# Block 0 masking moved from a Vector add to an identity matmul on TensorE, with ScalarE evacuating the score banks

A Trainium2 kernel in raw Bass, reviewed for correctness before it was run.

## The reference

~~~python
import numpy as np
import jax
import jax.numpy as jnp
def _softmax(x, axis=-1):
    return jax.nn.softmax(x, axis=axis)
def _gelu(x):
    return jax.nn.gelu(x, approximate=True)
def _silu(x):
    return jax.nn.silu(x)
def _sigmoid(x):
    return jax.nn.sigmoid(x)
def _layernorm(x, axis=-1, eps=1e-05):
    m = jnp.mean(x, axis=axis, keepdims=True)
    v = jnp.var(x, axis=axis, keepdims=True)
    return (x - m) / jnp.sqrt(v + eps)
def _scatter_add(tgt, idx, src, axis=0):
    return tgt.at[idx].add(src)
def _segment_sum(src, seg, n):
    return jax.ops.segment_sum(src, seg, n)
kernel_name = 'mk_adj_ffn_d1_adj_r2_e92dcb'
def setup_inputs(seed: int=0):
    np.random.seed(seed)
    _w = jnp.asarray
    def _rec_inputs():
        import jax
        import jax.numpy as jnp
        _gk = jax.random.key(seed)
        x = -1.394e-06 + 0.9999 * jax.random.normal(jax.random.fold_in(_gk, 1), (4096, 256), jnp.float32)
        _w = (1.0 + jnp.arange(4096, dtype=jnp.float32)) ** (-0.5)
        _w = _w / _w.mean()
        _pij = jnp.clip(0.000976562 * _w[:, None] * _w[None, :], 0.0, 1.0)
        _a = jax.random.uniform(jax.random.fold_in(_gk, 2), (4096, 4096)) < _pij
        _a = jnp.logical_or(_a, jnp.eye(4096, dtype=bool))
        adj = _a
        return (x, adj)
    x, adj = _rec_inputs()
    def _L0_gnn_setup():
        import jax, jax.numpy as jnp
        import numpy as np
        import math
        N = 4096
        D_IN = 256
        LOCAL_D = 256
        GLOBAL_D = 256
        key = jax.random.key(seed)
        ks = jax.random.split(key, 16)
        s = 1.0 / math.sqrt(D_IN)
        adj = jax.random.bernoulli(ks[0], 0.01, (N, N))
        adj = adj | jnp.eye(N, dtype=bool)
        return {'adj_matrix': adj, 'x': jax.random.normal(ks[1], (N, D_IN), jnp.float32), 'masked_x': jax.random.normal(ks[2], (N, D_IN), jnp.float32), 'Wlq': jax.random.normal(ks[3], (D_IN, LOCAL_D), jnp.float32) * s, 'Wlk': jax.random.normal(ks[4], (D_IN, LOCAL_D), jnp.float32) * s, 'Wlv': jax.random.normal(ks[5], (D_IN, D_IN), jnp.float32) * s, 'blv': jax.random.normal(ks[6], (D_IN,), jnp.float32) * 0.01, 'Wgq': jax.random.normal(ks[7], (D_IN, GLOBAL_D), jnp.float32) * s, 'Wgk': jax.random.normal(ks[8], (D_IN, GLOBAL_D), jnp.float32) * s, 'Wgv': jax.random.normal(ks[9], (D_IN, D_IN), jnp.float32) * s, 'bgv': jax.random.normal(ks[10], (D_IN,), jnp.float32) * 0.01, 'Wes': jax.random.normal(ks[11], (D_IN, 1), jnp.float32) * s, 'Wev': jax.random.normal(ks[12], (D_IN, D_IN), jnp.float32) * s, 'bev': jax.random.normal(ks[13], (D_IN,), jnp.float32) * 0.01}
    _L0_gnn_all = _L0_gnn_setup()
    _L0_gnn_in = {k: v for k, v in _L0_gnn_all.items() if k in ('masked_x', 'Wlq', 'Wlk', 'Wlv', 'blv', 'Wgq', 'Wgk', 'Wgv', 'bgv', 'Wes', 'Wev', 'bev')}
    del _L0_gnn_all
    def _L0_ffn_setup():
        import jax, jax.numpy as jnp
        import numpy as np
        MICRO_BATCHES = 2
        TOP_K = 2
        D = 256
        E = 8
        B, S = (8, 4096)
        key = jax.random.key(seed)
        ks = jax.random.split(key, 12)
        s = 0.02
        return {'x': jax.random.normal(ks[0], (B, S, D), dtype=jnp.float32), 'ln_g': jnp.ones((D,), jnp.float32), 'ln_b': jnp.zeros((D,), jnp.float32), 'attn_w': jax.random.normal(ks[1], (D, D), jnp.float32) * s, 'attn_b': jnp.zeros((D,), jnp.float32), 'gate_w': jax.random.normal(ks[2], (E, D), jnp.float32) * s, 'fc1_w': jax.random.normal(ks[3], (E, 4 * D, D), jnp.float32) * s, 'fc1_b': jnp.zeros((E, 4 * D), jnp.float32), 'fc2_w': jax.random.normal(ks[4], (E, D, 4 * D), jnp.float32) * s, 'fc2_b': jnp.zeros((E, D), jnp.float32), 'next_w': jax.random.normal(ks[5], (D, D), jnp.float32) * s, 'next_b': jnp.zeros((D,), jnp.float32)}
    _L0_ffn_all = _L0_ffn_setup()
    _L0_ffn_in = {k: v for k, v in _L0_ffn_all.items() if k in ('ln_g', 'ln_b', 'attn_w', 'attn_b', 'gate_w', 'fc1_w', 'fc1_b', 'fc2_w', 'fc2_b', 'next_w', 'next_b')}
    del _L0_ffn_all
    return {'x': x, 'adj': adj, 'L0_gnn_masked_x': _L0_gnn_in['masked_x'], 'L0_gnn_Wlq': _L0_gnn_in['Wlq'], 'L0_gnn_Wlk': _L0_gnn_in['Wlk'], 'L0_gnn_Wlv': _L0_gnn_in['Wlv'], 'L0_gnn_blv': _L0_gnn_in['blv'], 'L0_gnn_Wgq': _L0_gnn_in['Wgq'], 'L0_gnn_Wgk': _L0_gnn_in['Wgk'], 'L0_gnn_Wgv': _L0_gnn_in['Wgv'], 'L0_gnn_bgv': _L0_gnn_in['bgv'], 'L0_gnn_Wes': _L0_gnn_in['Wes'], 'L0_gnn_Wev': _L0_gnn_in['Wev'], 'L0_gnn_bev': _L0_gnn_in['bev'], 'L0_ffn_ln_g': _L0_ffn_in['ln_g'], 'L0_ffn_ln_b': _L0_ffn_in['ln_b'], 'L0_ffn_attn_w': _L0_ffn_in['attn_w'], 'L0_ffn_attn_b': _L0_ffn_in['attn_b'], 'L0_ffn_gate_w': _L0_ffn_in['gate_w'], 'L0_ffn_fc1_w': _L0_ffn_in['fc1_w'], 'L0_ffn_fc1_b': _L0_ffn_in['fc1_b'], 'L0_ffn_fc2_w': _L0_ffn_in['fc2_w'], 'L0_ffn_fc2_b': _L0_ffn_in['fc2_b'], 'L0_ffn_next_w': _L0_ffn_in['next_w'], 'L0_ffn_next_b': _L0_ffn_in['next_b']}
def reference(x, adj, L0_gnn_masked_x, L0_gnn_Wlq, L0_gnn_Wlk, L0_gnn_Wlv, L0_gnn_blv, L0_gnn_Wgq, L0_gnn_Wgk, L0_gnn_Wgv, L0_gnn_bgv, L0_gnn_Wes, L0_gnn_Wev, L0_gnn_bev, L0_ffn_ln_g, L0_ffn_ln_b, L0_ffn_attn_w, L0_ffn_attn_b, L0_ffn_gate_w, L0_ffn_fc1_w, L0_ffn_fc1_b, L0_ffn_fc2_w, L0_ffn_fc2_b, L0_ffn_next_w, L0_ffn_next_b):
    import jax
    import jax.numpy as jnp
    def _L0_gnn_ref(adj_matrix, x, masked_x, Wlq, Wlk, Wlv, blv, Wgq, Wgk, Wgv, bgv, Wes, Wev, bev):
        import jax, jax.numpy as jnp
        import numpy as np
        import math
        N = 4096
        D_IN = 256
        LOCAL_D = 256
        GLOBAL_D = 256
        scale = 1.0 / math.sqrt(D_IN)
        x_bar = jnp.mean(x, axis=0, keepdims=True)
        lQ = masked_x @ Wlq
        lK = x @ Wlk
        lV = x @ Wlv + blv
        gQ = masked_x @ Wgq
        gK = x_bar @ Wgk
        gV = x_bar @ Wgv + bgv
        es = masked_x @ Wes
        eV = masked_x @ Wev + bev
        local_scores = lQ @ lK.T * scale
        local_scores = jnp.where(adj_matrix, local_scores, jnp.float32(-1000000000.0))
        global_scores = gQ @ gK.T * scale
        max_score = jnp.maximum(jnp.max(local_scores, axis=1, keepdims=True), jnp.maximum(global_scores, es))
        le = jnp.exp(local_scores - max_score)
        ge = jnp.exp(global_scores - max_score)
        ee = jnp.exp(es - max_score)
        denom = jnp.sum(le, axis=-1, keepdims=True) + ge + ee
        res = le / denom @ lV + ge / denom * gV + ee / denom * eV
        x_recon = jnp.maximum(res, masked_x)
        return x_recon
    def _L0_ffn_ref(x, ln_g, ln_b, attn_w, attn_b, gate_w, fc1_w, fc1_b, fc2_w, fc2_b, next_w, next_b):
        import jax, jax.numpy as jnp
        import numpy as np
        MICRO_BATCHES = 2
        TOP_K = 2
        D = 256
        E = 8
        B, S = (8, 4096)
        b, s, d = x.shape
        xf = x.reshape(b * s, d)
        mu = jnp.mean(xf, axis=-1, keepdims=True)
        var = jnp.var(xf, axis=-1, keepdims=True)
        normed = (xf - mu) / jnp.sqrt(var + 1e-05) * ln_g + ln_b
        x_attn = normed @ attn_w.T + attn_b + xf
        logits = x_attn @ gate_w.T
        _scores, _indices = jax.lax.top_k(logits, TOP_K)
        e = fc1_w.shape[0]
        t = b * s // (MICRO_BATCHES * e)
        tok = x_attn.reshape(MICRO_BATCHES, e, t, d)
        h = jnp.einsum('meti,ehi->meth', tok, fc1_w) + fc1_b[None, :, None, :]
        h = jax.nn.gelu(h, approximate=False)
        y = jnp.einsum('meth,edh->metd', h, fc2_w) + fc2_b[None, :, None, :]
        yf = y.reshape(b * s, d)
        out = jax.nn.gelu(yf @ next_w.T + next_b, approximate=False)
        return out.reshape(b, s, d)
    x = x + _L0_gnn_ref(adj, _layernorm(x, axis=-1), L0_gnn_masked_x, L0_gnn_Wlq, L0_gnn_Wlk, L0_gnn_Wlv, L0_gnn_blv, L0_gnn_Wgq, L0_gnn_Wgk, L0_gnn_Wgv, L0_gnn_bgv, L0_gnn_Wes, L0_gnn_Wev, L0_gnn_bev)
    x = x + _L0_ffn_ref(_layernorm(x, axis=-1)[None], L0_ffn_ln_g, L0_ffn_ln_b, L0_ffn_attn_w, L0_ffn_attn_b, L0_ffn_gate_w, L0_ffn_fc1_w, L0_ffn_fc1_b, L0_ffn_fc2_w, L0_ffn_fc2_b, L0_ffn_next_w, L0_ffn_next_b)[0]
    return x
_drawn_inputs = setup_inputs
def setup_inputs(seed=0):
    import zlib
    import numpy as np
    out = dict(_drawn_inputs(seed))
    spreads = {'L0_ffn_ln_g': (1.0, 0.6),
     'L0_ffn_ln_b': (0.0, 0.8),
     'L0_ffn_attn_b': (0.0, 0.8),
     'L0_ffn_fc1_b': (0.0, 0.8),
     'L0_ffn_fc2_b': (0.0, 0.639),
     'L0_ffn_next_b': (0.0, 0.665)}
    factors = {'L0_gnn_blv': 8.0,
     'L0_gnn_Wgq': 8.0,
     'L0_gnn_Wgk': 8.0,
     'L0_gnn_Wgv': 32.986,
     'L0_gnn_bgv': 50.249,
     'L0_gnn_bev': 50.219,
     'L0_ffn_attn_w': 8.0,
     'L0_ffn_fc1_w': 3.826,
     'L0_ffn_fc2_w': 3.6,
     'L0_ffn_next_w': 2.821}
    for name, (base, spread) in spreads.items():
        noise = np.random.default_rng([zlib.crc32(name.encode()), seed]).standard_normal(out[name].shape)
        drawn = base * np.exp(spread * noise) if base else spread * noise
        out[name] = jnp.asarray(drawn.astype(out[name].dtype))
    for name, factor in factors.items():
        out[name] = (out[name] * factor).astype(out[name].dtype)
    return out
~~~

## The kernel before

This version passed the check below.

Parts that the change does not touch are left out, as marked.

~~~python
import concourse.bass as bass
from concourse import mybir
from contextlib import ExitStack
fp32 = mybir.dt.float32
fp32r = mybir.dt.float32r
uint8 = mybir.dt.uint8
ALU = mybir.AluOpType
ACT = mybir.ActivationFunctionType
AX = mybir.AxisListType
N, D, E, HID = 4096, 256, 8, 1024
P = 128
KD = D // P
NT = N // P
CH = 512
TG = CH // P
NG = N // CH
HB = HID // P
RUN = 2 * P
SCALE = 1.0 / 16.0
MASKED = -1.0e9 / SCALE
EPS = 1e-5
WLV, WEV, WATT, WNEXT = range(4)
BLOCKS = E
KT = NT
TILES = BLOCKS * KT
LEAD = 5
LAG = KT + LEAD
SLOTS = 37
AHEAD = 2
LASTS = KT - 1
VRING = 3
LATE = 7
PAIRS = TILES // 2
def wait(engine, semaphore, value):
    if isinstance(value, int) and value <= 0:
        return
    engine.wait_ge(semaphore, value)
def split_product(nc, out, lhs, rhs, start=True, stop=True):
    pairs = [(lh, rh, k, len(lhs)) for k, (lh, rh) in enumerate(zip(lhs, rhs))]
    for (l_hi, l_lo), (r_hi, r_lo), k, n in pairs:
# ... lines 41 to 44 left out
def gnn_moe_kernel(nc, x, mx, mxT, adj, wlqT, wlkT, wgkT, wgqT, wgv, bgv, wes, wlv, blv, wev, bev,
                   ln_g, ln_b, attn_wT, attn_b, next_wT, next_b, b1, b2, wffn, out):
    def scratch(name, shape, dt=fp32):
        return nc.dram_tensor(name, shape, dt, kind="Internal").ap()
# ... lines 49 to 57 left out
    with ctx:
        def sb(name, shape, dt=fp32):
            return ctx.enter_context(nc.sbuf_tensor(name, shape, dt))
# ... lines 61 to 74 left out
        def ps(stack, name, shape=(P, CH)):
            return stack.enter_context(nc.psum_tensor(name, list(shape), fp32))
        def sem(name):
            return ctx.enter_context(nc.semaphore(name))
# ... lines 79 to 93 left out
        slots_at = nc.sbuf_base
        SLOT = CH * 4
        rings_at = slots_at + SLOTS * SLOT
        scores = nc.alloc_sbuf_tensor_at("scores", [P, SLOTS, CH], fp32, offset=slots_at)
        rings = region(rings_at, nc.sbuf_usable_end)
        qw_hi = rings("qw_hi", [P, KD, D], fp32r)
        qw_lo = rings("qw_lo", [P, KD, D], fp32r)
        q_at = rings_at + 2 * SLOT
        q_lo = rings("q_lo", [P, 2, KD, CH], fp32r)
        q_hi = rings("q_hi", [P, 2, KD, CH], fp32r)
        adj8 = rings("adj8", [P, 2, 4 * CH], uint8)
        bias = rings("bias", [P, 2, CH])
        mxt = rings("mxt", [P, D])
        gv_b = rings("gv_b", [P, D])
        bev_b = rings("bev_b", [P, D])
        flow_at = q_at + 8 * SLOT + 4 * CH * 2 + 2 * SLOT + 3 * D * 4
        p_hi = rings("p_hi", [P, 3, CH], fp32r)
        p_all = rings("p_all", [P, 2, CH])
        p_lo = rings("p_lo", [P, 2, CH], fp32r)
        p_late = nc.alloc_sbuf_tensor_at("p_late", [P, LATE, CH], fp32r, offset=flow_at)
        low_scores = nc.alloc_sbuf_tensor_at("low_scores", [P, SLOTS, CH], fp32r, offset=slots_at)
        v_in = rings("v_in", [P, VRING, 2, 2 * D], fp32r)
        uT_at = flow_at + 13 * SLOT
        uT = rings("uT", [P, KD, CH])
        uT_low = nc.alloc_sbuf_tensor_at("uT_low", [P, KD, CH], fp32r, offset=uT_at)
# ... lines 119 to 164 left out
        tops = region(uT_at, uT_at + 2 * SLOT)
        wlv0_b = tops("wlv0_b", [P, D])
        blv_row = tops("blv_row", [1, D])
        xbar_c = tops("xbar_c", [P, KD, P])
        ones = tops("ones", [P, P])
        share = tops("share", [P, P])
        before = region(flow_at, uT_at)
        mg_lo = before("mg_lo", [P, KD, CH], fp32r)
        mg_raw = nc.alloc_sbuf_tensor_at("mg_raw", [P, KD, CH], fp32, offset=flow_at)
        mx0 = nc.alloc_sbuf_tensor_at("mx0", [P, TG, D], fp32, offset=flow_at)
        mg_hi = before("mg_hi", [P, KD, CH], fp32r)
        vst = before("vst", [P, 2, TG, 2 * D], fp32r)
        def masked_parts(n):
            return (mg_raw, mg_hi, mg_lo) if n < 2 else (m_raw, m_hi, m_lo)
        x_in = [sem(f"x_in{i}") for i in range(2)]
        m_loaded = sem("m_loaded")
        wq_loaded, wg_loaded, w_loaded, rows_loaded, wlv_loaded = (
            sem(n) for n in ("wq_loaded", "wg_loaded", "w_loaded", "rows_loaded", "wlv_loaded"))
        ident_ready, consts_ready, ones_ready = sem("ident_ready"), sem("consts_ready"), sem("ones_ready")
        stats_done, mv_ready, veps_ready, rstd_ready, ln_ready = (
            sem(n) for n in ("stats_done", "mv_ready", "veps_ready", "rstd_ready", "ln_ready"))
        nmr_ready, vhi_ready, vlo_ready, tr_done, thi_ready, tlo_ready = (
            sem(n) for n in ("nmr_ready", "vhi_ready", "vlo_ready", "tr_done", "thi_ready", "tlo_ready"))
        v_stored = [sem(f"v_stored{i}") for i in range(2)]
        mhi_ready, mlo_ready, mlo_0_ready, q_done = (sem(n) for n in ("mhi_ready", "mlo_ready", "mlo_0_ready", "q_done"))
# ... lines 190 to 207 left out
        def load_adjacency(sp, g):
            sp.dma_start(adj8[:, g % 2], adj[g // (KT // 4), g % (KT // 4)]).then_inc(adj_in[g % 2], 16)
        def load_values(sp, i):
            home, loaded, _ = values_at(i)
            sp.dma_start(home.bitcast(fp32), v_dram[2 * i % KT:2 * i % KT + 2].rearrange("t p c -> p t c")).then_inc(loaded, 16)
        def load_masked_rows(sp, n, j):
            row = j // 2 * (N // 2) + n * RUN + j % 2 * P
            sp.dma_start(mxt[:, :], mx[row:row + P]).then_inc(mx_loaded, 16)
        s_ps = [ps(ctx, f"s_ps{i}") for i in range(3)]
        u_ps = [ps(ctx, f"u_ps{k}") for k in range(KD)]
        kept_ps = ps(ctx, "kept_ps")
        mb_ps = ps(ctx, "mb_ps")
        mt_ps = ps(ctx, "mt_ps")
        tr_ps, q_ps = u_ps, [mb_ps, mt_ps]
        qw_ps, gw_ps, attc_ps = s_ps
        def query_bank(n, m):
            return q_ps[m] if n < 2 else mt_ps
        score_done, bias_ready, masked, kept, centred = (
            sem(n) for n in ("score_done", "bias_ready", "masked", "kept", "centred"))
        phi_ready, pall_ready, plo_ready, pv_done = (sem(n) for n in ("phi_ready", "pall_ready", "plo_ready", "pv_done"))
        late_low_ready = sem("late_low_ready")
        turned, local_ready, top_ready, spread_ready, spread_done = (
            sem(n) for n in ("turned", "local_ready", "top_ready", "spread_ready", "spread_done"))
        extra_dotted, extra_topped, gap_ready, extra_exped = (
            sem(n) for n in ("extra_dotted", "extra_topped", "gap_ready", "extra_exped"))
        u0_copied, u1_copied, uhigh_ready, ulow_ready, u_stored = (
            sem(n) for n in ("u0_copied", "u1_copied", "uhigh_ready", "ulow_ready", "u_stored"))
        row_stored, sums_loaded, gsum_ready, den_ready, coef_ready, coef_stored = (
            sem(n) for n in ("row_stored", "sums_loaded", "gsum_ready", "den_ready", "coef_ready", "coef_stored"))
        STEPS = TILES + LAG
        def ends_block(t):
            x = t - LAG
            return x // KT - 1 if x >= KT and x % KT == 0 else None
# ... lines 241 to 245 left out
        LAST = TILES - KT
        IN_HIGH = PAIRS - 13
        IN_LOW = IN_HIGH + HB // 2
        AGAIN = IN_LOW + HB // 2
# ... lines 250 to 272 left out
        LATE_SLOTS = (2, 0, 3, 5, 4, 1, 6)
# ... lines 274 to 298 left out
        HR = 4
        WLEFT = 3
# ... lines 301 to 362 left out
        with nc.Block() as block:
            @block.sync
            def _(sp):
# ... lines 366 to 411 left out
                def first_loads(i):
                    if i == -5:
                        sp.wait_ge(score_done, TILES)
                        sp.wait_ge(masked, TILES)
                        load_turned(0)
                        sp.dma_start(uT_hi[:, :, :].bitcast(fp32), uhi_dram[0]).then_inc(u_loaded, 16)
# ... lines 418 to 462 left out
                def group(g):
# ... lines 464 to 471 left out
                    if g + 2 < NG:
                        sp.wait_ge(ln_ready, g + 1)
                        load_x(g + 2)
                    if g > 0:
# ... lines 476 to 481 left out
                    if 0 < g < NG:
                        sp.wait_ge(bias_ready, 4 * g)
                        load_adjacency(sp, g + 1)
                    if g == 4:
                        sp.wait_ge(wlo_ready, 4)
                        sp.dma_start(whi_dram, w_high[:, :, :, :].bitcast(fp32)).then_inc(w_stored, 16)
                        sp.dma_start(wlo_dram, w_low[:, :, :, :].bitcast(fp32)).then_inc(w_stored, 16)
                    if g == 5:
                        sp.dma_start(wes_b[:, :], wes.partition_broadcast(P)).then_inc(wes_loaded, 16)
# ... lines 491 to 501 left out
                load_x(1)
                sp.dma_start(lng[:, :], ln_g).then_inc(rows_loaded, 16)
                sp.dma_start(lnb[:, :], ln_b).then_inc(rows_loaded, 16)
                sp.dma_start(attnb_c[:, :], attn_b).then_inc(rows_loaded, 16)
                load_adjacency(sp, 0)
                load_adjacency(sp, 1)
                for g in range(NG + 1):
                    group(g)
                load_masked_rows(sp, 1, 0)
                for h in range(2):
                    sp.wait_ge(v_stored[h], 16 * (NG // 2))
                for i in range(VRING):
                    load_values(sp, i)
                sp.dma_start(b1_c[:, :], b1).then_inc(b_loaded, 16)
                sp.dma_start(b2_c[:, :], b2).then_inc(b_loaded, 16)
                for t in range(KT, STEPS + 9):
                    n, k = divmod(t, KT)
                    if t % 4 == 0 and 2 <= t // 4 + 1 < TILES // 4:
                        sp.wait_ge(bias_ready, t)
                        load_adjacency(sp, t // 4 + 1)
                    i = (t - LAG + 4) // 2
                    if (t - LAG) % 2 == 0 and VRING <= i < IN_HIGH:
                        sp.wait_ge(pv_done, values_free(i))
                        load_values(sp, i)
                    first_loads(t - LAG - LAST)
# ... lines 527 to 555 left out
                for e in range(E + 1):
# ... lines 557 to 573 left out
                    if e + 2 < E:
                        for i in range(4):
                            load_weights(e + 2, i)
                sp.wait_ge(w_stored, 32)
                sp.wait_ge(u_stored, 32 * BLOCKS)
                sp.wait_ge(coef_stored, 16 * BLOCKS)
                for m in range(2):
                    sp.wait_ge(out_stored[m], 16 * E + 16)
            @block.gpsimd
            def _(pool):
                def bias_of(t):
                    if t % 4 == 0:
                        g = t // 4
                        pool.wait_ge(adj_in[g % 2], 16 * (g // 2) + 16)
                    wait(pool, masked, t - 1)
                    nc.gpsimd.tensor_scalar(bias[:, t % 2], adj8[:, t // 4 % 2, t % 4 * CH:(t % 4 + 1) * CH], -MASKED, MASKED,
                                            ALU.mult, ALU.add).then_inc(bias_ready, 1)
                def low_weight(y):
                    pool.wait_ge(phi_ready, y + 1)
                    pool.wait_ge(pall_ready, y + 1)
                    if y < LAST:
                        wait(pool, pv_done, y - 1)
                    nc.gpsimd.tensor_tensor(out=low_part(y), in0=whole_part(y), in1=high_part(y).bitcast(fp32),
                                            op=ALU.subtract).then_inc(plo_ready, 1)
                def low_result(n, k):
                    pool.wait_ge(uhigh_ready, n + 1)
                    if k == 0:
                        pool.wait_ge(row_stored, 16 * n + 16)
                    nc.gpsimd.tensor_tensor(out=uT_low[:, k], in0=uT[:, k], in1=uT_high[:, k].bitcast(fp32),
                                            op=ALU.subtract).then_inc(ulow_ready, 1)
                def deviations(n, q):
                    pool.wait_ge(cmv_ready, 4 * n + 2 * q + 2)
                    nc.gpsimd.tensor_scalar(cve[:, q, 0], cmv[:, q, :, 1], EPS, 0.0, ALU.add, ALU.add).then_inc(cve_ready, 1)
                    nc.gpsimd.tensor_scalar(cve[:, q, 1], cmv[:, q, :, 1], 1.0 + EPS, EPS * EPS, ALU.mult, ALU.add).then_inc(cve_ready, 1)
                    pool.wait_ge(cve_ready, 4 * n + 2 * q + 2)
                    nc.gpsimd.tensor_tensor(out=crstd[:, q], in0=cve[:, q], in1=mhalf4[:, :, :], op=ALU.pow).then_inc(crstd_ready, 1)
                def low_weights(e, j):
                    pool.wait_ge(ehi_ready, 8 * e + j + 1)
                    if e == 0:
                        pool.wait_ge(pv_done, 2 * (IN_LOW + j // 2) + 2 if j < HB - 2 else TILES)
                    nc.gpsimd.tensor_tensor(out=e_lo[:, j], in0=raw[:, j], in1=e_hi[:, j].bitcast(fp32), op=ALU.subtract).then_inc(elo_ready, 1)
                def low_masked(n):
                    pool.wait_ge(mthi_ready, n + 1)
                    if n == 0:
                        pool.wait_ge(pall_ready, LAST - 2)
                    nc.gpsimd.tensor_tensor(out=mT_lo[:, :, :], in0=mT[:, :, :], in1=mT_hi[:, :, :].bitcast(fp32),
                                            op=ALU.subtract).then_inc(mtlo_ready, 1)
                def output(e, m):
                    pool.wait_ge(zg_ready, 2 * e + m + 1)
                    wait(pool, out_stored[m], 16 * e)
                    pool.wait_ge(x1_moved, 16 * e + 16)
                    nc.gpsimd.tensor_tensor(out=o4[:, m], in0=zg[:, m], in1=x1_here[:, 2 * m:2 * m + 2], op=ALU.add).then_inc(o_ready, 1)
                def beside(i):
                    if i == 1:
# ... lines 628 to 636 left out
                def reciprocal_deviation(g):
                    pool.wait_ge(mv_ready, 4 * g + 4)
                    nc.gpsimd.tensor_scalar(veps[:, :], mv[:, g % 2, :, 1], EPS, 0.0, ALU.add, ALU.add).then_inc(veps_ready, 1)
                    pool.wait_ge(veps_ready, g + 1)
                    nc.gpsimd.tensor_tensor(out=rstd[:, g % 2, :], in0=veps[:, :], in1=mhalf[:, :], op=ALU.pow).then_inc(rstd_ready, 1)
                def low_queries_input(n, k):
                    raw, high, low = masked_parts(n)
                    pool.wait_ge(mhi_ready, n + 1)
                    nc.gpsimd.tensor_tensor(out=low[:, k], in0=raw[:, k], in1=high[:, k].bitcast(fp32),
                                            op=ALU.subtract).then_inc((mlo_0_ready, mlo_ready)[k], 1)
                def low_values(g, h):
                    tiles = slice(2 * h, 2 * h + 2)
                    pool.wait_ge(vhi_ready, g + 1)
                    nc.gpsimd.tensor_tensor(out=vst[:, g % 2, tiles, D:2 * D], in0=lnf[g % 2][:, tiles], in1=vst[:, g % 2, tiles, 0:D].bitcast(fp32),
                                            op=ALU.subtract).then_inc(vlo_ready, 1)
                def low_weight_matrix(n):
                    pool.wait_ge(whi_ready, n + 1)
                    w = (WEV, WNEXT, WLV, WATT)[n]
                    nc.gpsimd.tensor_tensor(out=w_low[:, w], in0=w_all[:, w], in1=w_high[:, w].bitcast(fp32),
                                            op=ALU.subtract).then_inc(wlo_ready, 1)
                nc.gpsimd.memset(mhalf[:, :], -0.5).then_inc(consts_ready, 1)
                nc.gpsimd.memset(ident[:, :], 0.0).then_inc(ident_ready, 1)
                pool.wait_ge(ident_ready, 1)
                nc.gpsimd.affine_select(out=ident[:, :], in_=ident[:, :], compare_op=ALU.not_equal, fill=1.0, base=0,
                                        pattern=[[-1, P]], channel_multiplier=1).then_inc(ident_ready, 1)
                nc.gpsimd.memset(ones[:, :], 1.0).then_inc(consts_ready, 1)
                nc.gpsimd.memset(share[:, :], 1.0 / N).then_inc(consts_ready, 1)
                nc.gpsimd.memset(mhalf4[:, :, :], -0.5).then_inc(half_ready, 1)
                pool.wait_ge(consts_ready, 3)
                reciprocal_deviation(0)
                low_queries_input(0, 0)
# ... lines 668 to 727 left out
                        low_weights(n, 4)
            @block.vector
            def _(dve):
                def centre(y):
                    n, k = divmod(y, KT)
                    if k == 0:
                        dve.wait_ge(spread_done, n + 1)
                    dve.wait_ge(masked, y + 1)
                    nc.vector.tensor_tensor(scores[:, y % SLOTS], scores[:, y % SLOTS], mb_ps[:, :], ALU.subtract).then_inc(centred, 1)
                def mask(t):
                    dve.wait_ge(score_done, t + 1)
                    dve.wait_ge(bias_ready, t + 1)
                    if t == 16:
                        dve.wait_ge(wlo_ready, 4)
                    if t == 20:
                        dve.wait_ge(w_stored, 32)
                    if t == 32:
                        dve.wait_ge(vlo_ready, 2 * NG)
                        dve.wait_ge(tr_done, 2 * NG)
                    if t == 34:
                        dve.wait_ge(rows_done, 1)
                    wait(dve, phi_ready, t - SLOTS + 1)
                    wait(dve, pall_ready, t - SLOTS + 1)
                    nc.vector.tensor_tensor(scores[:, t % SLOTS], s_ps[t % 3][:, :], bias[:, t % 2], ALU.add).then_inc(masked, 1)
                def keep(t):
                    n, k = divmod(t, KT)
                    if k == 0:
                        return
                    dve.wait_ge(masked, t + 1)
                    if k == 1:
                        nc.vector.tensor_tensor(kept_ps[:, :], scores[:, (t - 1) % SLOTS], scores[:, t % SLOTS], ALU.max).then_inc(kept, 1)
                        return
                    dve.wait_ge(kept, LASTS * n + k - 1)
                    if k == LASTS:
                        wait(dve, turned, n)
                        if n == 0:
                            dve.wait_ge(vlo_ready, 2 * NG)
                            dve.wait_ge(tr_done, 2 * NG)
                        elif n < BLOCKS - 1:
                            dve.wait_ge(q_done, 2 * n + 4)
# ... lines 768 to 795 left out
                def take_second(n):
                    dve.wait_ge(pv_done, KT * n + KT)
                    if n == 0:
                        dve.wait_ge(rows_done, 1)
# ... lines 800 to 814 left out
                def late_low(y):
                    dve.wait_ge(phi_ready, y + 1)
                    dve.wait_ge(pall_ready, y + 1)
                    nc.vector.tensor_tensor(low_part(y), whole_part(y), high_part(y).bitcast(fp32), ALU.subtract).then_inc(late_low_ready, 1)
                def low(out, whole, high, done):
                    nc.vector.tensor_tensor(out, whole, high.bitcast(fp32), ALU.subtract).then_inc(done, 1)
                def extra_rows(n, tiles):
                    for tt in tiles:
                        dve.wait_ge(ktg_ready, 4 * n + tt + 1)
# ... lines 824 to 836 left out
                def residual(n, q):
# ... lines 838 to 840 left out
                    if n == q == 0:
                        dve.wait_ge(pall_ready, LAST - 2)
                    nc.vector.tensor_tensor(resm[:, :, :], res[:, tiles], mx4[:, tiles], ALU.max).then_inc(resm_ready, 1)
                    dve.wait_ge(resm_ready, 2 * n + q + 1)
                    wait(dve, x1_saved, 16 * n)
                    nc.vector.tensor_tensor(x1_next[:, tiles], resm[:, :, :], x4[:, tiles], ALU.add).then_inc(x1_ready, 1)
                def moments(n, q):
                    dve.wait_ge(x1_ready, 2 * n + q + 1)
# ... lines 849 to 979 left out
                def low_queries(n, k):
                    dve.wait_ge(qhi_ready, 2 * n + k + 1)
                    nc.vector.tensor_tensor(q_lo[:, n % 2, k], query_bank(n, k)[:, :], q_hi[:, n % 2, k].bitcast(fp32),
                                            ALU.subtract).then_inc(qlo_ready, 1)
                def low_turned(g, k):
                    dve.wait_ge(thi_ready, 2 * g + k + 1)
                    nc.vector.tensor_tensor(lnT_lo[:, k, g * CH:(g + 1) * CH], tr_ps[k][:, :],
                                            lnT_hi[:, k, g * CH:(g + 1) * CH].bitcast(fp32), ALU.subtract).then_inc(tlo_ready, 1)
                def first_extra(j, row, out, scale, kind, count):
                    nc.vector.tensor_tensor_reduce(out=out, in0=mx0[:, j], in1=row[:, :], scale=scale, scalar=0.0,
# ... lines 990 to 1003 left out
                for g in range(NG + 1):
                    t = 4 * g - 4
                    if g + 1 < NG:
                        shift(g + 1)
                    if g == NG:
                        dve.wait_ge(thi_ready, 2 * NG)
                        nc.vector.tensor_reduce(xtotal[:, :], xsum[:, :, :], AX.X, ALU.add).then_inc(xtotal_ready, 1)
                        dve.wait_ge(xtotal_ready, 1)
                        dve.wait_ge(consts_ready, 3)
                        for k in range(KD):
                            nc.vector.tensor_scalar(xbar_c[:, k], share[:, :], xtotal[:, k:k + 1], None, ALU.mult).then_inc(xbar_ready, 1)
                    for i in range(4):
                        if g > 0:
                            mask(t + i)
                            keep(t + i)
                        if i == 0 and g < NG:
                            for k in range(KD):
                                low_turned(g, k)
                        if i == 1 and 0 < g and g + 2 < NG:
                            first_moments(g + 2)
                        if i == 1 and g == 4:
                            for k in range(KD):
                                low_queries(1, k)
                        if i == 1 and g == NG:
                            dve.wait_ge(xbar_added, 1)
                            nc.vector.tensor_scalar(xbar_c[0:1, 0], mb_ps[0:1, 0:P], -1.0, 1.0, ALU.mult, ALU.add).then_inc(xbar_fixed, 1)
                        if i == 2 and g == 1:
                            low_queries_input(1)
# ... lines 1032 to 1100 left out
            def _(act):
                def exponentials(y):
                    act.wait_ge(centred, y + 1)
                    if y == 0:
                        act.wait_ge(extra_dotted, 2 * TG)
                        for h in range(2):
                            act.wait_ge(v_stored[h], 16 * (NG // 2))
                    wait(act, pv_done, y - 2 if y < LAST else late_slot_free(y - LAST))
                    if y in (LAST + 2, LAST + 4):
                        act.wait_ge(plo_ready, LAST - 1 + (y - LAST - 2) // 2)
                    nc.scalar.activation(high_part(y), scores[:, y % SLOTS], ACT.Exp, scale=SCALE).then_inc(phi_ready, 1)
                    if 2 <= y < LAST:
                        if is_late(y - 2):
                            act.wait_ge(late_low_ready, late_lows(y - 1))
                        else:
                            act.wait_ge(plo_ready, y - 1 - late_lows(y - 1))
                    nc.scalar.activation(whole_part(y), scores[:, y % SLOTS], ACT.Exp, scale=SCALE).then_inc(pall_ready, 1)
                def high_queries_input(n):
                    raw, high, _ = masked_parts(n)
# ... lines 1120 to 1122 left out
                    else:
                        wait(act, u_stored, 32 * (n - 2))
                    nc.scalar.activation(high[:, :, :], raw[:, :, :], ACT.Copy).then_inc(mhi_ready, 1)
                def high_queries(n, k):
                    act.wait_ge(q_done, 2 * n + k + 1)
# ... lines 1128 to 1144 left out
                def high_weights(e, j):
                    act.wait_ge(raw_in[j // 2], 16 * e + 16)
                    wait(act, fc2_done, 8 * e + j - 7)
                    if e == 0:
                        act.wait_ge(pv_done, 2 * (IN_HIGH + j // 2) + 2 if j < HB - 2 else 2 * PAIRS - 2)
                    high(e_hi[:, j], raw[:, j], ehi_ready)
                def scaled_rows(n):
                    act.wait_ge(coef_ready, 3 * n + 3)
                    act.wait_ge(u_stored, 32 * n + 32)
                    for tt in range(TG):
                        nc.scalar.activation(kt_out[:, tt], gv_b[:, :], ACT.Copy, scale=coefs[:, 1, tt:tt + 1]).then_inc(ktg_ready, 1)
                def high_masked(n):
                    act.wait_ge(mt_loaded, 32 * n + 32)
# ... lines 1158 to 1165 left out
                def keep_first(n, q):
# ... lines 1167 to 1170 left out
                    for m in range(KD):
                        nc.scalar.activation(xa[:, q, m * RUN:(m + 1) * RUN], (vp_ps, xt_ps)[q][:, m * RUN:(m + 1) * RUN], ACT.Identity,
                                             bias=attc_c[:, m:m + 1]).then_inc(xaf_ready, 1)
                def high_input(n, q):
                    qs = slice(q * RUN, (q + 1) * RUN)
# ... lines 1176 to 1209 left out
                def expert(e):
                    n = e + 1
                    for j in range(HB):
                        act.wait_ge(fc1_done, 8 * e + j + 1)
                        wait(act, fc2_done, 8 * e + j + 1 - HR)
                        nc.scalar.activation(h_ps[j % 2][:, :], h_ps[j % 2][:, :], ACT.Gelu,
                                             bias=b1_c[:, 8 * e + j:8 * e + j + 1]).then_inc(gelu_done, 1)
                        act.wait_ge(gelu_done, 8 * e + j + 1)
                        high(h_hi[:, j % HR], h_ps[j % 2][:, :], hhi_ready)
# ... lines 1219 to 1237 left out
                                high_input(n, 1)
                        if e > 0 and j in (2, 4):
                            last_gelu(e - 1, j // 2 - 1)
                        if n + 1 < E and j == 6:
                            high_masked(n + 1)
                    wait(act, z_done, 2 * e)
                    for k in range(KD):
                        if k == 0:
                            act.wait_ge(y_half_done, e + 1)
                        else:
                            act.wait_ge(fc2_done, 8 * e + 8)
                        nc.scalar.activation(y_hi[:, k], y_ps[k][:, :], ACT.Identity, bias=b2_c[:, 2 * e + k:2 * e + k + 1]).then_inc(yhi_ready, 1)
                def normalise(g):
                    act.wait_ge(nmr_ready, g + 1)
                    act.wait_ge(ones_ready, 2)
                    wait(act, tr_done, 2 * g - 2)
                    wait(act, vlo_ready, 2 * g - 2)
                    for j in range(TG):
                        last = nc.scalar.activation(lnf[g % 2][:, j, 1:D], xg[:, g % 2, j, 1:D], ACT.Identity, scale=rstd[:, g % 2, j:j + 1],
                                                    bias=nmr[:, g % 2, j:j + 1])
                    last.then_inc(ln_ready, 1)
                def high_values(g):
                    act.wait_ge(ln_ready, g + 1)
                    wait(act, v_stored[g % 2], 16 * (g // 2))
                    nc.scalar.activation(vst[:, g % 2, :, 0:D], lnf[g % 2][:, :, :], ACT.Copy).then_inc(vhi_ready, 1)
                def high_weight_matrix(w):
                    nc.scalar.activation(w_high[:, w], w_all[:, w], ACT.Copy).then_inc(whi_ready, 1)
                normalise(0)
                high_queries_input(0)
                act.wait_ge(qw_ready, 2)
                nc.scalar.activation(qw_hi[:, :, :], qw[:, :, :], ACT.Copy).then_inc(qwhi_ready, 1)
                for g in range(NG):
                    for k in range(KD):
                        act.wait_ge(tr_done, 2 * g + k + 1)
                        nc.scalar.activation(lnT_hi[:, k, g * CH:(g + 1) * CH], tr_ps[k][:, :], ACT.Copy,
                                             accum_out=xsum[:, k, g:g + 1]).then_inc(thi_ready, 1)
                    if g + 1 < NG:
                        normalise(g + 1)
                    if g == 0:
                        for k in range(KD):
                            high_queries(0, k)
                        act.wait_ge(gw_done, 1)
                        nc.scalar.activation(wq_in[:, 0], gw_ps[:, :].rearrange("p (k n) -> p k n", k=KD), ACT.Copy).then_inc(gw_ready, 1)
                    high_values(g)
                    if g == 0:
                        act.wait_ge(w_loaded, 64)
                        high_weight_matrix(WEV)
                        high_weight_matrix(WNEXT)
                    if g == 1:
                        high_queries_input(1)
                    if g == 2:
                        act.wait_ge(rows_loaded, 16 * 3)
                        act.wait_ge(attc_done, 1)
                        for k in range(KD):
                            nc.scalar.activation(w_all[:, WATT, k], w_all[:, WATT, k], ACT.Copy,
                                                 scale=lng[:, k:k + 1]).then_inc(attg_ready, 1)
                        act.wait_ge(wlv_ready, 3)
                        high_weight_matrix(WLV)
                        act.wait_ge(attg_ready, 2)
                        high_weight_matrix(WATT)
                    if g == 3:
                        for k in range(KD):
                            high_queries(1, k)
                for t in range(KT, STEPS):
                    n, k = divmod(t, KT)
                    ended = ends_block(t)
                    if ended is not None:
                        take_first(ended)
                    for y in exponentials_in(t):
                        exponentials(y)
                    if n > 0 and k == 5 and n <= BLOCKS:
                        extra_weights(n - 1)
                    if k == 22 and n + 1 < BLOCKS:
                        high_queries_input(n + 1)
                    if k in (26, 29) and n + 1 < BLOCKS:
                        high_queries(n + 1, k // 29)
# ... lines 1314 to 1323 left out
                    expert(e)
                for m in range(2):
                    act.wait_ge(o_ready, 2 * (E - 1))
                    last_gelus(m)
            @block.tensor
            def _(pe):
                def score(t):
                    n, k = divmod(t, KT)
                    if k == 0:
                        pe.wait_ge(qlo_ready, 2 * n + 2)
                    wait(pe, masked, t - 2)
                    ks = slice(k * P, (k + 1) * P)
                    split_product(nc, s_ps[t % 3][:, :], [(lnT_hi[:, d, ks], lnT_lo[:, d, ks]) for d in range(KD)],
                                  [(q_hi[:, n % 2, d], q_lo[:, n % 2, d]) for d in range(KD)]).then_inc(score_done, 1)
                def weigh(x):
                    n, k = divmod(x, KT)
                    i = x // 2
                    if k == 0:
                        wait(pe, u0_copied, n)
                        wait(pe, u1_copied, n)
                    values, loaded, count = values_at(i)
                    if x % 2 == 0:
                        pe.wait_ge(loaded, count)
                    pe.wait_ge(phi_ready, x + 1)
                    for d in range(KD):
                        for part in range(2):
# ... lines 1350 to 1352 left out
                    if is_late(x):
                        pe.wait_ge(late_low_ready, late_lows(x + 1))
                    else:
                        pe.wait_ge(plo_ready, x + 1 - late_lows(x + 1))
# ... lines 1357 to 1367 left out
                def spread_tops(n):
                    pe.wait_ge(spread_ready, n + 1)
                    wait(pe, centred, KT * n)
                    for j in range(TG):
                        last = nc.tensor.transpose(mb_ps[:, j * P:(j + 1) * P], top_spread[:, j], ident[:, :])
# ... lines 1373 to 1375 left out
                def project(n, tt):
                    if n == tt == 0:
                        pe.wait_ge(masked, TILES)
                        pe.wait_ge(w_back, 32)
                    if tt == 0:
# ... lines 1381 to 1391 left out
                    split_product(nc, bank[:, D:2 * D], [(mT_hi[:, k, ts], mT_lo[:, k, ts]) for k in range(KD)],
                                  parts(w_hi, w_lo, WEV, slice(None))).then_inc(proj_done, 1)
                def turn(bank, tiles, q):
                    for k in range(KD):
                        for s in range(2):
# ... lines 1397 to 1611 left out
def kernel(**inputs):
# ... lines 1613 to 1634 left out
    for name, a in arrays.items():
        fed[f"in_{name}"] = np.ascontiguousarray(a)
        args.append(nc.dram_tensor(f"in_{name}", a.shape, mybir.dt.from_np(a.dtype), kind="ExternalInput").ap())
    args.append(nc.dram_tensor("result", (N, D), fp32, kind="ExternalOutput").ap())
# ... lines 1639 to 1642 left out
~~~

## The change

For the first block of scores, the adjacency bias is now accumulated into the score bank by one extra TensorE matmul, an identity times a bias tile held as fp32r. ScalarE then copies the finished bank to the score slots, which takes the masking add off VectorE while VectorE is busy with layer-norm work. The mask constant becomes a power of two so that it is exact in fp32r. ScalarE's normalisation is split in two so that the score copies interleave with it, and the waits that protect aliased memory move along with the writes.

~~~diff
--- before.py
+++ after.py
@@ -16,9 +16,9 @@
 NG = N // CH
 HB = HID // P
 RUN = 2 * P
 SCALE = 1.0 / 16.0
-MASKED = -1.0e9 / SCALE
+MASKED = -float(2 ** 34)
 EPS = 1e-5
 WLV, WEV, WATT, WNEXT = range(4)
 BLOCKS = E
 KT = NT
@@ -102,8 +102,9 @@
         q_lo = rings("q_lo", [P, 2, KD, CH], fp32r)
         q_hi = rings("q_hi", [P, 2, KD, CH], fp32r)
         adj8 = rings("adj8", [P, 2, 4 * CH], uint8)
         bias = rings("bias", [P, 2, CH])
+        turned_bias = nc.alloc_sbuf_tensor_at("turned_bias", [P, 2, CH], fp32r, offset=q_at + 8 * SLOT + 4 * CH * 2)
         mxt = rings("mxt", [P, D])
         gv_b = rings("gv_b", [P, D])
         bev_b = rings("bev_b", [P, D])
         flow_at = q_at + 8 * SLOT + 4 * CH * 2 + 2 * SLOT + 3 * D * 4
@@ -173,8 +174,9 @@
         mg_raw = nc.alloc_sbuf_tensor_at("mg_raw", [P, KD, CH], fp32, offset=flow_at)
         mx0 = nc.alloc_sbuf_tensor_at("mx0", [P, TG, D], fp32, offset=flow_at)
         mg_hi = before("mg_hi", [P, KD, CH], fp32r)
         vst = before("vst", [P, 2, TG, 2 * D], fp32r)
+        ident_high = before("ident_high", [P, P], fp32r)
         def masked_parts(n):
             return (mg_raw, mg_hi, mg_lo) if n < 2 else (m_raw, m_hi, m_lo)
         x_in = [sem(f"x_in{i}") for i in range(2)]
         m_loaded = sem("m_loaded")
@@ -224,9 +226,9 @@
             return q_ps[m] if n < 2 else mt_ps
         score_done, bias_ready, masked, kept, centred = (
             sem(n) for n in ("score_done", "bias_ready", "masked", "kept", "centred"))
         phi_ready, pall_ready, plo_ready, pv_done = (sem(n) for n in ("phi_ready", "pall_ready", "plo_ready", "pv_done"))
-        late_low_ready = sem("late_low_ready")
+        late_low_ready, ident_high_ready = sem("late_low_ready"), sem("ident_high_ready")
         turned, local_ready, top_ready, spread_ready, spread_done = (
             sem(n) for n in ("turned", "local_ready", "top_ready", "spread_ready", "spread_done"))
         extra_dotted, extra_topped, gap_ready, extra_exped = (
             sem(n) for n in ("extra_dotted", "extra_topped", "gap_ready", "extra_exped"))
@@ -510,8 +512,10 @@
                 load_masked_rows(sp, 1, 0)
                 for h in range(2):
                     sp.wait_ge(v_stored[h], 16 * (NG // 2))
                 for i in range(VRING):
+                    if i == VRING - 1:
+                        sp.wait_ge(score_done, KT)
                     load_values(sp, i)
                 sp.dma_start(b1_c[:, :], b1).then_inc(b_loaded, 16)
                 sp.dma_start(b2_c[:, :], b2).then_inc(b_loaded, 16)
                 for t in range(KT, STEPS + 9):
@@ -584,10 +588,10 @@
                 def bias_of(t):
                     if t % 4 == 0:
                         g = t // 4
                         pool.wait_ge(adj_in[g % 2], 16 * (g // 2) + 16)
-                    wait(pool, masked, t - 1)
-                    nc.gpsimd.tensor_scalar(bias[:, t % 2], adj8[:, t // 4 % 2, t % 4 * CH:(t % 4 + 1) * CH], -MASKED, MASKED,
+                    wait(pool, score_done if t < KT else masked, t - 1)
+                    nc.gpsimd.tensor_scalar(turned_bias[:, t % 2] if t < KT else bias[:, t % 2], adj8[:, t // 4 % 2, t % 4 * CH:(t % 4 + 1) * CH], -MASKED, MASKED,
                                             ALU.mult, ALU.add).then_inc(bias_ready, 1)
                 def low_weight(y):
                     pool.wait_ge(phi_ready, y + 1)
                     pool.wait_ge(pall_ready, y + 1)
@@ -736,12 +740,8 @@
                     nc.vector.tensor_tensor(scores[:, y % SLOTS], scores[:, y % SLOTS], mb_ps[:, :], ALU.subtract).then_inc(centred, 1)
                 def mask(t):
                     dve.wait_ge(score_done, t + 1)
                     dve.wait_ge(bias_ready, t + 1)
-                    if t == 16:
-                        dve.wait_ge(wlo_ready, 4)
-                    if t == 20:
-                        dve.wait_ge(w_stored, 32)
                     if t == 32:
                         dve.wait_ge(vlo_ready, 2 * NG)
                         dve.wait_ge(tr_done, 2 * NG)
                     if t == 34:
@@ -1012,12 +1012,14 @@
                         dve.wait_ge(consts_ready, 3)
                         for k in range(KD):
                             nc.vector.tensor_scalar(xbar_c[:, k], share[:, :], xtotal[:, k:k + 1], None, ALU.mult).then_inc(xbar_ready, 1)
                     for i in range(4):
+                        if i == 0 and 0 < g < NG:
+                            low_turned(g, 0)
+                            low_turned(g, 1)
                         if g > 0:
-                            mask(t + i)
                             keep(t + i)
-                        if i == 0 and g < NG:
+                        if i == 0 and g == 0:
                             for k in range(KD):
                                 low_turned(g, k)
                         if i == 1 and 0 < g and g + 2 < NG:
                             first_moments(g + 2)
@@ -1246,34 +1248,53 @@
                             act.wait_ge(y_half_done, e + 1)
                         else:
                             act.wait_ge(fc2_done, 8 * e + 8)
                         nc.scalar.activation(y_hi[:, k], y_ps[k][:, :], ACT.Identity, bias=b2_c[:, 2 * e + k:2 * e + k + 1]).then_inc(yhi_ready, 1)
-                def normalise(g):
+                def keep_score(t):
+                    act.wait_ge(score_done, t + 1)
+                    if t == 16:
+                        act.wait_ge(wlo_ready, 4)
+                    if t == 20:
+                        act.wait_ge(w_stored, 32)
+                    nc.scalar.activation(scores[:, t], s_ps[t % 3][:, :], ACT.Copy).then_inc(masked, 1)
+                def normalise(g, tiles=range(TG)):
                     act.wait_ge(nmr_ready, g + 1)
                     act.wait_ge(ones_ready, 2)
                     wait(act, tr_done, 2 * g - 2)
                     wait(act, vlo_ready, 2 * g - 2)
-                    for j in range(TG):
+                    for j in tiles:
                         last = nc.scalar.activation(lnf[g % 2][:, j, 1:D], xg[:, g % 2, j, 1:D], ACT.Identity, scale=rstd[:, g % 2, j:j + 1],
                                                     bias=nmr[:, g % 2, j:j + 1])
-                    last.then_inc(ln_ready, 1)
+                    if TG - 1 in tiles:
+                        last.then_inc(ln_ready, 1)
                 def high_values(g):
                     act.wait_ge(ln_ready, g + 1)
                     wait(act, v_stored[g % 2], 16 * (g // 2))
                     nc.scalar.activation(vst[:, g % 2, :, 0:D], lnf[g % 2][:, :, :], ACT.Copy).then_inc(vhi_ready, 1)
                 def high_weight_matrix(w):
                     nc.scalar.activation(w_high[:, w], w_all[:, w], ACT.Copy).then_inc(whi_ready, 1)
+                act.wait_ge(ident_ready, 2)
+                nc.scalar.activation(ident_high[:, :], ident[:, :], ACT.Copy).then_inc(ident_high_ready, 1)
                 normalise(0)
                 high_queries_input(0)
                 act.wait_ge(qw_ready, 2)
                 nc.scalar.activation(qw_hi[:, :, :], qw[:, :, :], ACT.Copy).then_inc(qwhi_ready, 1)
                 for g in range(NG):
+                    t = 4 * g - 4
+                    if g > 1:
+                        keep_score(t - 1)
                     for k in range(KD):
                         act.wait_ge(tr_done, 2 * g + k + 1)
                         nc.scalar.activation(lnT_hi[:, k, g * CH:(g + 1) * CH], tr_ps[k][:, :], ACT.Copy,
                                              accum_out=xsum[:, k, g:g + 1]).then_inc(thi_ready, 1)
                     if g + 1 < NG:
-                        normalise(g + 1)
+                        normalise(g + 1, range(2))
+                    if g > 0:
+                        keep_score(t)
+                    if g + 1 < NG:
+                        normalise(g + 1, range(2, TG))
+                    if g > 0:
+                        keep_score(t + 1)
                     if g == 0:
                         for k in range(KD):
                             high_queries(0, k)
                         act.wait_ge(gw_done, 1)
@@ -1297,8 +1318,12 @@
                         high_weight_matrix(WATT)
                     if g == 3:
                         for k in range(KD):
                             high_queries(1, k)
+                    if g > 0:
+                        keep_score(t + 2)
+                for t in range(KT - 5, KT):
+                    keep_score(t)
                 for t in range(KT, STEPS):
                     n, k = divmod(t, KT)
                     ended = ends_block(t)
                     if ended is not None:
@@ -1332,10 +1357,15 @@
                     if k == 0:
                         pe.wait_ge(qlo_ready, 2 * n + 2)
                     wait(pe, masked, t - 2)
                     ks = slice(k * P, (k + 1) * P)
-                    split_product(nc, s_ps[t % 3][:, :], [(lnT_hi[:, d, ks], lnT_lo[:, d, ks]) for d in range(KD)],
-                                  [(q_hi[:, n % 2, d], q_lo[:, n % 2, d]) for d in range(KD)]).then_inc(score_done, 1)
+                    last = split_product(nc, s_ps[t % 3][:, :], [(lnT_hi[:, d, ks], lnT_lo[:, d, ks]) for d in range(KD)],
+                                         [(q_hi[:, n % 2, d], q_lo[:, n % 2, d]) for d in range(KD)], stop=t >= KT)
+                    if t < KT:
+                        pe.wait_ge(bias_ready, t + 1)
+                        pe.wait_ge(ident_high_ready, 1)
+                        last = nc.tensor.matmul(s_ps[t % 3][:, :], ident_high[:, :], turned_bias[:, t % 2], start=False, stop=True)
+                    last.then_inc(score_done, 1)
                 def weigh(x):
                     n, k = divmod(x, KT)
                     i = x // 2
                     if k == 0:
~~~

## The check

The check is the build for the chip, then a run in the instruction-level simulator with its race detector on. The run must end, and the outputs must be finite and agree with the reference within bounds. The ways it can end:

A. it passes
B. a data race: two accesses to the same memory (SBUF, PSUM or DRAM) that nothing orders, a PSUM bank conflict among them
C. a semaphore race: a wait that different increments can meet, or an increment or clear that is not ordered with a wait and can change what the wait sees
D. deadlock or hang: instructions wait on each other for ever, whether the build finds the cycle, the simulator stops, or the run times out
E. NaN or inf turns up in an output or on the way
F. wrong values: finite, but they differ from the reference by more than the check allows
G. a read of memory that was never written or still holds another tile's data, or an access out of bounds
H. the build refuses the kernel: no space, an operand or instruction that the hardware rules do not allow, or a check of the builder such as low-precision accumulation
I. the chip stops the program with an error

## The review, before the run

**`masked` changes producer.** ScalarE increments it in `keep_score` for t < 32, and VectorE increments it in `mask` for t >= 32. The copies cover 0, 1, 2 at g=1, then 4g-5 to 4g-2 for g=2..7 (up to 26), then `range(KT - 5, KT)` for 27..31. Each tile is copied once and in order.

`score(32)` needs only `masked` >= 30, so `mask(32)` might seem able to increment ahead of copies 30 and 31. VectorE first runs `keep(31)`, whose `dve.wait_ge(masked, t + 1)` requires all 32 ScalarE increments. That closes the semaphore race.

**Score banks.** `wait(pe, masked, t - 2)` means copy t-3 has finished before `s_ps[t % 3]` is rewritten. The first product still starts the group. `stop=t >= KT` leaves it open, the identity matmul closes it, and only that last instruction increments `score_done`.

**Bias buffers.**
- `turned_bias` sits at `q_at + 8 * SLOT + 4 * CH * 2`, exactly over `bias`: q_lo and q_hi take 8 slots and adj8 takes 4096 bytes.
- Pool rewrites half t%2 after `score_done` >= t-1, so the matmul of t-2 has read it. TensorE waits for `bias_ready` >= t+1.
- At the handover, t=32 waits for `masked` >= 31 and t=33 for 32. Both imply that the earlier matmuls finished.

**`ident_high`.** mg_lo, mg_hi and vst use 2+2+8 of the 13 slots, so the 512-byte identity fits in slot 12. That slot is the second half of `v_in[2]`. The new `sp.wait_ge(score_done, KT)` before the third `load_values` protects it. No block-0 score visibly depends on a later SP transfer, so SP does not block itself. The writer waits for `ident_ready` 2 and the reader for `ident_high_ready`.

**Aliased score slots.** The waits at t=16 (`wlo_ready`) and t=20 (`w_stored`) now stand on the engine that does the write. They also order ScalarE's own earlier reads and writes of `w_all` and `w_high`. Other early buffers reach ScalarE through `nmr_ready`, `ln_ready`, the transposes and `score_done`. `centre` and `keep` both wait on `masked` before reading.

**Split `normalise`.** `ln_ready` is incremented only by the half that contains tile 3. ScalarE runs in order, and the old code also signalled four tiles on the last one.

**Numerics.** 2^34 is exact, so an edge gives 2^34 - 2^34 = 0. A masked entry becomes about -1.07e9 after SCALE, and Exp gives 0. Identity products are exact and no infinity appears.

**Deadlock, the place of least trust.** ScalarE now blocks on scores in the middle of its preparation loop.
- TensorE can run through score 4g-2 on the copies made before `lnT_hi` of group g. A transpose placed among those scores therefore does not cycle.
- `low_turned(g)` waits for `thi_ready`, which follows copy 4g-5. VectorE already needed that copy for `keep(4g-5)`.
- `high_values(g)` now stands behind copy 4g-3, which needs `bias_of(4g-3)`. Pool's `low_values(g, h)` waits for `vhi_ready`. If Pool called it before `bias_of(4g-3)`, the cycle would be Pool, ScalarE, TensorE, Pool.
- The same test applies to `low_weight_matrix(2)` and `(3)`, which follow copy 5.
- Pool's loop is not shown. Placing copies 4g-4 and 4g-3 before `high_values` and copy 4g-2 after it fits a Pool loop that issues two biases before the low halves. Splitting the low halves by h also suggests that they are interleaved with the biases.
- `high_queries(1, k)` at g=3 holds back copy 10. TensorE can still reach score 12, which should be past the second set of queries.

A second residual risk is an ordering in unseen code that relied on `masked` meaning VectorE progress. The visible users (`score`, `bias_of`, `keep`, `centre`) do not need that meaning. `first_loads` and `project` also wait on `masked`, for `TILES`, and VectorE still makes the last of those increments.

The build looks sound: one more semaphore, matching fp32r operands, and Pool and ScalarE already write fp32r elsewhere.

Chances: A 71%, B 8%, C 3%, D 11%, E 1%, F 2%, G 1%, H 2%, I 1%.

Forecast: A

## The result

The version failed with a data race.

~~~text
RaceCondition: Single-core race (core 0)
READ(lnT_lo) without proper synchronization with prior op WRITE(lnT_lo) which is DVE instruction #129, but this READ is only synchronized with DVE instructions through #120.
Prior Instruction I-3212 : DVE TensorTensor wait:S[thi_ready]>=15 out=[dt.float32r@lnT_lo_set+3584:[[8192, 128], [1, 512]]] in=[dt.float32@u_ps0_set:[[512, 128], [1, 512]], dt.float32@lnT_hi_set+3584:[[8192, 128], [1, 512]]] op=AluOpType.subtract  update:S[tlo_ready]++1
Current Instruction I-9638 :  PE Matmult out=[dt.float32@s_ps1_set:[[512, 128], [1, 512]]] in=[dt.float32r@q_hi_53_set:[[2048, 128], [1, 512]], dt.float32r@lnT_lo_set+3584:[[8192, 128], [1, 128]]] start_tensor_calc=False stop_tensor_calc=False tile_size=(128, 128) tile_position=(0, 0) 
~~~

## The repair

A later version passed the same check. Against the failing version:

~~~diff
--- before.py
+++ after.py
@@ -1351,18 +1351,20 @@
                     act.wait_ge(o_ready, 2 * (E - 1))
                     last_gelus(m)
             @block.tensor
             def _(pe):
                 def score(t):
                     n, k = divmod(t, KT)
                     if k == 0:
                         pe.wait_ge(qlo_ready, 2 * n + 2)
                     wait(pe, masked, t - 2)
+                    if t < KT and t % 4 == 0:
+                        pe.wait_ge(tlo_ready, t // 2 + 2)
                     ks = slice(k * P, (k + 1) * P)
                     last = split_product(nc, s_ps[t % 3][:, :], [(lnT_hi[:, d, ks], lnT_lo[:, d, ks]) for d in range(KD)],
                                          [(q_hi[:, n % 2, d], q_lo[:, n % 2, d]) for d in range(KD)], stop=t >= KT)
                     if t < KT:
                         pe.wait_ge(bias_ready, t + 1)
                         pe.wait_ge(ident_high_ready, 1)
                         last = nc.tensor.matmul(s_ps[t % 3][:, :], ident_high[:, :], turned_bias[:, t % 2], start=False, stop=True)
                     last.then_inc(score_done, 1)
                 def weigh(x):
~~~

## Why

**The lost order.** `score` reads `lnT_hi` and `lnT_lo`. ScalarE writes the first and VectorE writes the second, in `low_turned`. The printed `score` never waits on `tlo_ready`. For a tile of block 0 its waits are `qlo_ready` (only at k = 0), `masked`, `bias_ready` and `ident_high_ready`.

In the old version `wait(pe, masked, t - 2)` did two jobs. It guarded reuse of the score bank, and it also carried VectorE's progress.
- For the first tile of group g, t = 4g with g > 0, it demands `masked` >= 4g-2, so tile 4g-3 has been masked.
- VectorE's loop at trip g ran `mask(4g-4)` and `keep(4g-4)` at i = 0, then both calls of `low_turned(g, k)`, then `mask(4g-3)` at i = 1.
- The last increment needed therefore came from an instruction after both writes of `lnT_lo` for that group. The cover was exact, with no tile to spare.

The change gives these increments to ScalarE: `nc.scalar.activation(scores[:, t], s_ps[t % 3][:, :], ACT.Copy).then_inc(masked, 1)`. That copy waits on `score_done`, not on `tlo_ready`. `masked` now orders `lnT_hi` before the score, because ScalarE writes it before copy 4g-3. It says nothing of `lnT_lo`. `bias_ready` comes from Pool, whose wait in block 0 also moved from `masked` to `score_done`.

**The message.**
- The writer's `wait:S[thi_ready]>=15` is 2·7 + 0 + 1, and its input is `u_ps0`, so it is `low_turned(7, 0)`.
- Its output offset is 3584 = 7·512. The reader takes 128 columns from 3584 = 28·128, so it is a product of `score(28)`, d = 0. `s_ps1` agrees, since 28 % 3 = 1.
- That score waits for `masked` >= 26, which is ScalarE's copy of tile 25. The writer is VectorE's #129, and TensorE is ordered with VectorE only through #120.

**Why group 7.** This is an inference. `low_turned` reads the transpose banks, so the next group's transposes must be held until it has finished, and that hold would order earlier groups on TensorE if it stands ahead of their scores. Group 7 has no next group. TensorE's loop is left out, so the report does not settle whether earlier groups were covered this way. Nor does it settle which semaphore gave #120.

**The repair.** The lines that matter are these:

`if t < KT and t % 4 == 0:`
`pe.wait_ge(tlo_ready, t // 2 + 2)`

At t = 4g the threshold is 2g+2. `low_turned` increments twice a group, so this is exactly the count after group g. At t = 28 it is 16, which both writes of group 7 must reach. One wait per group is enough: tiles 4g to 4g+3 use only that group's columns, and TensorE issues them in order. Later blocks come after the wait at t = 28.

It closes no visible cycle. `low_turned(g)` waits for `thi_ready`, whose writer stands after copy 4g-5 when g > 1, and that copy itself waits only for score 4g-5.

This cures the fault, because the reader now waits on the writer's own semaphore. The repair diff has no other change. The identity matmul, the `turned_bias` overlay, the split `normalise`, the new mask constant and the delayed third `load_values` are the same in the passing version. Moving `low_turned` ahead of `keep` did not cause the race, since it only makes the write earlier.

## On a chip

It could do harm on a chip: TensorE could read `lnT_lo` columns before VectorE has written them, and those scores would get a wrong low part. This rests on the code and on the Trainium skill's page "Trainium Architecture — The Big Picture", which says that engines run in parallel and synchronise only through semaphores. VectorE's usual lead was not measured, so how often it would happen is not shown.

## The review in hindsight

The review noticed that `masked` changed its producer and even named the danger, "an ordering in unseen code that relied on `masked` meaning VectorE progress". It then cleared the visible code of it with "The visible users (`score`, `bias_of`, `keep`, `centre`) do not need that meaning." That was wrong for `score`. As an order on memory it had checked `masked` there as a guard on `s_ps[t % 3]`, and it did not trace the `split_product` operands `lnT_hi` and `lnT_lo` to their writers.

Listing those operands shows the gap. `lnT_lo` is written by VectorE in `low_turned`, which increments `tlo_ready`, and the printed `score` has no wait on `tlo_ready`. The old loop also shows what supplied the order: `low_turned(g, k)` at i = 0 stood ahead of the masking of tile 4g-3 at i = 1, and `score(4g)` waited for just that count.

A `tlo_ready` wait could have stood in TensorE's left-out lines, so reading could not prove the race. It did show that the place was open, and the review called it safe. The largest share of its doubt, 11%, went to a deadlock instead, chiefly through Pool, and B got 8%.

## What to carry to other kernels

When a semaphore's increments move to another engine, every waiter can lose the order on whatever the old engine had finished before each increment, not only on the write that the semaphore is named for. For each waiter, list all the operands it reads afterwards with the engine that writes each, and find a wait that reaches that engine at or past that write; here TensorE was ordered with VectorE, but only through #120. Count the old cover exactly: here one wait on `masked` also ordered `lnT_lo`. Values split into a high and a low part on different engines need the check for both parts.
